# Projection prologue: first key projection reordered chunk by chunk, context and key-weight splitting interleaved with the first layernorm, earlier x load, PE warm-up

A Trainium2 kernel in raw Bass, reviewed for correctness before it was run.

## The reference

~~~python
import numpy as np
import jax
import jax.numpy as jnp
def _softmax(x, axis=-1):
    return jax.nn.softmax(x, axis=axis)
def _gelu(x):
    return jax.nn.gelu(x, approximate=True)
def _silu(x):
    return jax.nn.silu(x)
def _sigmoid(x):
    return jax.nn.sigmoid(x)
def _layernorm(x, axis=-1, eps=1e-05):
    m = jnp.mean(x, axis=axis, keepdims=True)
    v = jnp.var(x, axis=axis, keepdims=True)
    return (x - m) / jnp.sqrt(v + eps)
def _scatter_add(tgt, idx, src, axis=0):
    return tgt.at[idx].add(src)
def _segment_sum(src, seg, n):
    return jax.ops.segment_sum(src, seg, n)
kernel_name = 'mk_xattn_ffn_d1_seqx_r2_e8336a'
def setup_inputs(seed: int=0):
    np.random.seed(seed)
    _w = jnp.asarray
    def _rec_inputs():
        import jax
        import jax.numpy as jnp
        _rk = jax.random.key(seed)
        x = 7.22e-05 + 1 * jax.random.normal(jax.random.fold_in(_rk, 1), (8, 512, 512), jnp.float32)
        _lenS = 512 - jax.random.randint(jax.random.fold_in(_rk, 7), (8,), 0, max(1, 512 // 4) + 1, jnp.int32)
        _lenS2 = 512 - jax.random.randint(jax.random.fold_in(_rk, 8), (8,), 0, max(1, 512 // 4) + 1, jnp.int32)
        _ctx_1024P = jax.random.normal(jax.random.fold_in(_rk, 11), (8, 16, 512), jnp.float32)
        _ctx_1024c = jax.random.dirichlet(jax.random.fold_in(_rk, 511), 0.3 * jnp.ones((16,), jnp.float32), (8, 512))
        _ctx_1024t = jnp.einsum('bsk,bkd->bsd', _ctx_1024c, _ctx_1024P)
        _ctx_1024t = _ctx_1024t * jax.lax.rsqrt(jnp.mean(jnp.square(_ctx_1024t)) + 1e-12) * 0.953939
        ctx_1024 = 4.13588e-05 + 0.999923 * (_ctx_1024t + 0.3 * jax.random.normal(jax.random.fold_in(_rk, 611), (8, 512, 512), jnp.float32))
        fside_1x16xSxS2_0 = 7.48737e-07 + 0.100011 * jax.random.normal(jax.random.fold_in(_rk, 13), (1, 16, 512, 512), jnp.float32)
        _validS = jnp.arange(512)[None, :] < _lenS[:, None]
        _validS2 = jnp.arange(512)[None, :] < _lenS2[:, None]
        _causal = jnp.tril(jnp.ones((512, 512), dtype=bool))
        mask_Bx1xSxS2_ik1 = jnp.where(jnp.broadcast_to(_validS2[:, None, None, :], (8, 1, 512, 512)), 1, 0).astype(jnp.int32)
        return (x, ctx_1024, fside_1x16xSxS2_0, mask_Bx1xSxS2_ik1)
    x, ctx_1024, fside_1x16xSxS2_0, mask_Bx1xSxS2_ik1 = _rec_inputs()
    def _L0_xattn_setup():
        import jax, jax.numpy as jnp
        import numpy as np
        B, S, D, H = (4, 1024, 512, 16)
        DK = D // H
        def _split_heads(x):
            b, s, _ = x.shape
            return x.reshape(b, s, H, DK).transpose(0, 2, 1, 3)
        key = jax.random.key(seed)
        ks = jax.random.split(key, 14)
        scale = 1.0 / np.sqrt(D)
        inp = {'Q': jax.random.normal(ks[0], (B, S, D), jnp.float32), 'K': jax.random.normal(ks[1], (B, S, D), jnp.float32), 'V': jax.random.normal(ks[2], (B, S, D), jnp.float32), 'mask': jax.random.randint(ks[3], (B, 1, S, S), 0, 2, jnp.int32), 'attn_bias': jax.random.normal(ks[4], (1, H, S, S), jnp.float32) * 0.1, 'Wq': jax.random.normal(ks[5], (D, D), jnp.float32) * scale, 'bq': jnp.zeros((D,), jnp.float32), 'Wk': jax.random.normal(ks[6], (D, D), jnp.float32) * scale, 'bk': jnp.zeros((D,), jnp.float32), 'Wv': jax.random.normal(ks[7], (D, D), jnp.float32) * scale, 'bv': jnp.zeros((D,), jnp.float32), 'Wo': jax.random.normal(ks[8], (D, D), jnp.float32) * scale, 'bo': jnp.zeros((D,), jnp.float32)}
        return inp
    _L0_xattn_all = _L0_xattn_setup()
    _L0_xattn_in = {k: v for k, v in _L0_xattn_all.items() if k in ('Wq', 'bq', 'Wk', 'bk', 'Wv', 'bv', 'Wo', 'bo')}
    del _L0_xattn_all
    def _L0_ffn_setup():
        import jax, jax.numpy as jnp
        import numpy as np
        TAU = 10.0
        EPS = 1e-06
        TOP_K = 8
        def _layernorm(x, g, b):
            mu = jnp.mean(x, axis=-1, keepdims=True)
            var = jnp.var(x, axis=-1, keepdims=True)
            return (x - mu) * jax.lax.rsqrt(var + 1e-05) * g + b
        def _unit_rows(W):
            n = jnp.linalg.norm(W, axis=1, keepdims=True)
            return W / jnp.maximum(n, EPS)
        key = jax.random.key(seed)
        ks = jax.random.split(key, 5)
        D, NB, H = (512, 256, 2048)
        B, S = (4, 1024)
        x = jax.random.normal(ks[0], (B, S, D), dtype=jnp.float32)
        W1 = jax.random.normal(ks[1], (H, D), dtype=jnp.float32) * (1.0 / np.sqrt(D))
        W2 = jax.random.normal(ks[2], (D, H), dtype=jnp.float32) * (1.0 / np.sqrt(H))
        ln_g = jnp.ones((D,), jnp.float32)
        ln_b = jnp.zeros((D,), jnp.float32)
        router_W = jax.random.normal(ks[3], (NB, D), dtype=jnp.float32) * 0.01
        router_b = jnp.zeros((NB,), jnp.float32)
        raw_U = jax.random.normal(ks[4], (NB, D), dtype=jnp.float32) * 0.02
        raw_V = jax.random.normal(jax.random.fold_in(key, 7), (NB, D), dtype=jnp.float32) * 0.02
        gamma = jnp.ones((1, 1, D), jnp.float32) * 0.1
        return {'x': x, 'W1': W1, 'W2': W2, 'ln_g': ln_g, 'ln_b': ln_b, 'router_W': router_W, 'router_b': router_b, 'raw_U': raw_U, 'raw_V': raw_V, 'gamma': gamma}
    _L0_ffn_all = _L0_ffn_setup()
    _L0_ffn_in = {k: v for k, v in _L0_ffn_all.items() if k in ('W1', 'W2', 'ln_g', 'ln_b', 'router_W', 'router_b', 'raw_U', 'raw_V', 'gamma')}
    del _L0_ffn_all
    return {'x': x, 'ctx_1024': ctx_1024, 'fside_1x16xSxS2_0': fside_1x16xSxS2_0, 'mask_Bx1xSxS2_ik1': mask_Bx1xSxS2_ik1, 'L0_xattn_Wq': _L0_xattn_in['Wq'], 'L0_xattn_bq': _L0_xattn_in['bq'], 'L0_xattn_Wk': _L0_xattn_in['Wk'], 'L0_xattn_bk': _L0_xattn_in['bk'], 'L0_xattn_Wv': _L0_xattn_in['Wv'], 'L0_xattn_bv': _L0_xattn_in['bv'], 'L0_xattn_Wo': _L0_xattn_in['Wo'], 'L0_xattn_bo': _L0_xattn_in['bo'], 'L0_ffn_W1': _L0_ffn_in['W1'], 'L0_ffn_W2': _L0_ffn_in['W2'], 'L0_ffn_ln_g': _L0_ffn_in['ln_g'], 'L0_ffn_ln_b': _L0_ffn_in['ln_b'], 'L0_ffn_router_W': _L0_ffn_in['router_W'], 'L0_ffn_router_b': _L0_ffn_in['router_b'], 'L0_ffn_raw_U': _L0_ffn_in['raw_U'], 'L0_ffn_raw_V': _L0_ffn_in['raw_V'], 'L0_ffn_gamma': _L0_ffn_in['gamma']}
def reference(x, ctx_1024, fside_1x16xSxS2_0, mask_Bx1xSxS2_ik1, L0_xattn_Wq, L0_xattn_bq, L0_xattn_Wk, L0_xattn_bk, L0_xattn_Wv, L0_xattn_bv, L0_xattn_Wo, L0_xattn_bo, L0_ffn_W1, L0_ffn_W2, L0_ffn_ln_g, L0_ffn_ln_b, L0_ffn_router_W, L0_ffn_router_b, L0_ffn_raw_U, L0_ffn_raw_V, L0_ffn_gamma):
    import jax
    import jax.numpy as jnp
    def _L0_xattn_ref(Q, K, V, mask, attn_bias, Wq, bq, Wk, bk, Wv, bv, Wo, bo):
        import jax, jax.numpy as jnp
        import numpy as np
        B, S, D, H = (4, 1024, 512, 16)
        DK = D // H
        def _split_heads(x):
            b, s, _ = x.shape
            return x.reshape(b, s, H, DK).transpose(0, 2, 1, 3)
        q = _split_heads(Q @ Wq.T + bq)
        k = _split_heads(K @ Wk.T + bk)
        v = _split_heads(V @ Wv.T + bv)
        scores = jnp.einsum('bhqd,bhkd->bhqk', q, k) / jnp.sqrt(jnp.float32(DK))
        scores = jnp.where(mask == 0, jnp.float32(-1000000000.0), scores)
        scores = scores + attn_bias
        probs = jax.nn.softmax(scores, axis=-1)
        out = jnp.einsum('bhqk,bhkd->bhqd', probs, v)
        out = out.transpose(0, 2, 1, 3).reshape(Q.shape[0], Q.shape[1], D)
        return out @ Wo.T + bo
    def _L0_ffn_ref(x, W1, W2, ln_g, ln_b, router_W, router_b, raw_U, raw_V, gamma):
        import jax, jax.numpy as jnp
        import numpy as np
        TAU = 10.0
        EPS = 1e-06
        TOP_K = 8
        def _layernorm(x, g, b):
            mu = jnp.mean(x, axis=-1, keepdims=True)
            var = jnp.var(x, axis=-1, keepdims=True)
            return (x - mu) * jax.lax.rsqrt(var + 1e-05) * g + b
        def _unit_rows(W):
            n = jnp.linalg.norm(W, axis=1, keepdims=True)
            return W / jnp.maximum(n, EPS)
        B, S, D = x.shape
        x_flat = x.reshape(-1, D)
        r_raw = _layernorm(x_flat, ln_g, ln_b) @ router_W.T + router_b
        r = jnp.clip(r_raw, -TAU, TAU)
        alpha = jax.nn.softplus(r)
        phi, idx = jax.lax.top_k(alpha, TOP_K)
        S_sum = jnp.sum(phi, axis=-1, keepdims=True)
        Z = phi / (S_sum + EPS) * jnp.tanh(S_sum)
        U_sel = _unit_rows(raw_U)[idx]
        V_sel = _unit_rows(raw_V)[idx]
        h_lat = jnp.einsum('nd,nkd->nk', x_flat, U_sel)
        dyn = jnp.einsum('nk,nkd->nd', h_lat * Z, V_sel).reshape(B, S, D) * gamma
        static = (jax.nn.gelu(x_flat @ W1.T, approximate=False) @ W2.T).reshape(B, S, D)
        return static + dyn
    x = x + _L0_xattn_ref(_layernorm(x, axis=-1), ctx_1024, ctx_1024, mask_Bx1xSxS2_ik1, fside_1x16xSxS2_0, L0_xattn_Wq, L0_xattn_bq, L0_xattn_Wk, L0_xattn_bk, L0_xattn_Wv, L0_xattn_bv, L0_xattn_Wo, L0_xattn_bo)
    x = x + _L0_ffn_ref(_layernorm(x, axis=-1), L0_ffn_W1, L0_ffn_W2, L0_ffn_ln_g, L0_ffn_ln_b, L0_ffn_router_W, L0_ffn_router_b, L0_ffn_raw_U, L0_ffn_raw_V, L0_ffn_gamma)
    return x
_drawn_inputs = setup_inputs
def setup_inputs(seed=0):
    import zlib
    import numpy as np
    out = dict(_drawn_inputs(seed))
    spreads = {'L0_xattn_bq': (0.0, 0.443),
     'L0_xattn_bk': (0.0, 0.8),
     'L0_xattn_bv': (0.0, 0.1),
     'L0_xattn_bo': (0.0, 0.1),
     'L0_ffn_ln_g': (1.0, 0.6),
     'L0_ffn_ln_b': (0.0, 0.8),
     'L0_ffn_router_b': (0.0, 0.8),
     'L0_ffn_gamma': (0.10000000149011612, 0.6)}
    factors = {'fside_1x16xSxS2_0': 8.0, 'L0_ffn_router_W': 8.0, 'L0_ffn_raw_U': 8.0, 'L0_ffn_raw_V': 8.0}
    for name, (base, spread) in spreads.items():
        noise = np.random.default_rng([zlib.crc32(name.encode()), seed]).standard_normal(out[name].shape)
        drawn = base * np.exp(spread * noise) if base else spread * noise
        out[name] = jnp.asarray(drawn.astype(out[name].dtype))
    for name, factor in factors.items():
        out[name] = (out[name] * factor).astype(out[name].dtype)
    return out
~~~

## The kernel before

This version passed the check below.

Parts that the change does not touch are left out, as marked.

~~~python
from contextlib import ExitStack
import concourse.bass as bass
from concourse import mybir
P = 128
F32 = mybir.dt.float32
F32R = mybir.dt.float32r
I32 = mybir.dt.int32
ALU = mybir.AluOpType
ACT = mybir.ActivationFunctionType
AX_X = mybir.AxisListType.X
PASSES = ((0, 0), (0, 1), (1, 0))
B, S, D, H = 8, 512, 512, 16
DK = D // H
NT = S // P
NC = D // P
HG = P // DK
FF = 2048
NF = FF // P
NB = 256
NL = NB // P
LN_EPS = 1e-5
UNIT_EPS = 1e-6
TAU = 10.0
MASKED = 1.0e9
QSCALE = -1.0 / float(DK) ** 0.5
def build(nc, x, ctxT, bias, mask, WqT, bq, WkT, bk, WvT, bv, WoT, bo, W1T, W2T,
          ln_g, ln_b, rWT, rb, rawU, rawV, gamma, out):
    q_d, k_d = (nc.dram_tensor(n, (NC * B, P, S), F32, kind="Internal").ap() for n in ("q_d", "k_d"))
    v_d = nc.dram_tensor("v_d", (NC * B, S, P), F32, kind="Internal").ap()
    pos_d = nc.dram_tensor("pos_d", (B, S, S), F32, kind="Internal").ap()
    att_d = nc.dram_tensor("att_d", (NC * B, P, S), F32, kind="Internal").ap()
    wo_d = nc.dram_tensor("wo_d", (2, P, NC * D), F32, kind="Internal").ap()
    wf_d = nc.dram_tensor("wf_d", (NF, P, 4, D), F32, kind="Internal").ap()
    with ExitStack() as top:
        ident = top.enter_context(nc.sbuf_tensor("ident", [P, P], F32))
        ones = top.enter_context(nc.sbuf_tensor("ones", [P, P], F32))
        neg_half = top.enter_context(nc.sbuf_tensor("neg_half", [P, NT], F32))
        ahead = Ahead(nc, top)
        project(nc, ident, ones, neg_half, x, ctxT, mask, WqT, bq, WkT, bk, WvT, bv, W1T, W2T,
                q_d, k_d, v_d, pos_d, wf_d, bias, WoT, wo_d, ahead)
        kept = Kept(nc, top)
        attend(nc, ident, bias, q_d, k_d, v_d, pos_d, att_d, x, wo_d, bo, rawU, rawV, kept, ahead)
        blend(nc, ident, ones, neg_half, x, att_d, ln_g, ln_b, rWT, rb, gamma, wf_d, kept, ahead, out)
class Ahead:
    def __init__(self, nc, stack):
        def sb(name, shape):
            return stack.enter_context(nc.sbuf_tensor("h_" + name, shape, F32))
# ... lines 48 to 50 left out
        self.qk_in = [stack.enter_context(nc.semaphore(f"h_qk_in{n}")) for n in range(NT)]
        self.bias_in = [stack.enter_context(nc.semaphore(f"h_bias_in{n}")) for n in range(NT)]
        self.pos_in, self.q_out, self.wf_out = (
            stack.enter_context(nc.semaphore("h_" + n)) for n in ("pos_in", "q_out", "wf_out"))
class Kept:
    def __init__(self, nc, stack):
        def sb(name, shape, dt=F32):
            return stack.enter_context(nc.sbuf_tensor("k_" + name, shape, dt))
# ... lines 59 to 62 left out
        self.wo_in, self.lat_in, self.bo_in, self.x_in, self.att_in, self.xb_done = (
            stack.enter_context(nc.semaphore("k_" + n))
            for n in ("wo_in", "lat_in", "bo_in", "x_in", "att_in", "xb_done"))
        self.y_out = [stack.enter_context(nc.semaphore(f"k_y_out{n}")) for n in range(2)]
# ... lines 67 to 73 left out
def behind(g, j, lag, steps, rounds):
    if j - lag >= 0:
        return None if isinstance(g, int) and g == rounds else (g, j - lag)
    return None if isinstance(g, int) and g == 0 else (g - 1, j - lag + steps)
def walk_rounds(eng, step, last, steps, rounds):
    for g in range(rounds):
        for j in range(steps):
            step(g, j, True)
    for j in range(last):
        step(rounds, j, False)
def project(nc, ident, ones, neg_half, x, ctxT, mask, WqT, bq, WkT, bk, WvT, bv, W1T, W2T,
            q_d, k_d, v_d, pos_d, wf_d, bias, WoT, wo_d, ahead):
    NPJ = 3 * NC
    NPB = 4
    with ExitStack() as ctx:
        def sb(name, shape, dt=F32):
            return ctx.enter_context(nc.sbuf_tensor("p_" + name, shape, dt))
        def sem(name):
            return ctx.enter_context(nc.semaphore("p_" + name))
        q_s = sb("q_s", [P, NC, S])
        wf_h, wf_l = sb("wf_h", [P, 2, 2, D], F32R), sb("wf_l", [P, 2, 2, D], F32R)
        x_raw = sb("x_raw", [P, NT, D])
        c_raw = sb("c_raw", [P, NC, S])
        m_raw = sb("m_raw", [P, NT, S], I32)
        w_h = [sb(f"w{n}_h", [P, NC, D], F32R) for n in "qkv"]
        w_l = [sb(f"w{n}_l", [P, NC, D], F32R) for n in "qkv"]
        xn = sb("xn", [P, NT, D])
        xT_h, xT_l = sb("xT_h", [P, NC, S], F32R), sb("xT_l", [P, NC, S], F32R)
        cT_h, cT_l = sb("cT_h", [P, NC, S], F32R), sb("cT_l", [P, NC, S], F32R)
        k_s = sb("k_s", [P, NC, S])
        v_s = sb("v_s", [P, NT, D])
# ... lines 105 to 117 left out
        ps_t = ctx.enter_context(nc.psum_tensor("p_ps_t", [P, NC, S], F32))
        ps_j = ctx.enter_context(nc.psum_tensor("p_ps_j", [P, NPB, D], F32))
# ... lines 120 to 125 left out
        piece_in = [sem(f"piece_in{c}") for c in range(NC)]
        piece_high, piece_low = sem("piece_high"), sem("piece_low")
        pos_done, min_done, fac_done, diag_done = sem("pos_done"), sem("min_done"), sem("fac_done"), sem("diag_done")
        stats_done, mv_done, var_done, rstd_done, xn_done = (
# ... lines 130 to 134 left out
        wo_in, wo_high, wo_low, wo_out = sem("wo_in"), sem("wo_high"), sem("wo_low"), sem("wo_out")
        projected, bank_free = sem("projected"), sem("bank_free")
        k_done = sem("k_done")
        pos_out, k_out, q_out, v_out = sem("pos_out"), sem("k_out"), ahead.q_out, sem("v_out")
        passed = sem("passed")
        K_AT, V_AT, Q_AT = 0, NC, NC + NT
        NVQ = NT + NC
# ... lines 142 to 147 left out
        def _(sp):
# ... lines 149 to 155 left out
            sp.sem_inc(wf_out, 64)
            def load_x(b):
                sp.dma_start(x_raw[:, :, :], tokens(x[b])).then_inc(x_in, 16)
            def load_c(b):
                sp.dma_start(c_raw[:, :, :], tokens(ctxT[b])).then_inc(c_in, 16)
            def load_m(b):
                sp.dma_start(m_raw[:, :, :], tokens(mask[b])).then_inc(m_in, 16)
# ... lines 163 to 177 left out
            def load_ahead(part):
                if part == 0:
# ... lines 180 to 185 left out
                    sp.wait_ge(k_out, 16 * (NT + 1))
                else:
                    for n in (2 * part - 2, 2 * part - 1):
                        sp.dma_start(ahead.q[:, n, :], q_d[n]).then_inc(ahead.qk_in[n], 16)
                        sp.dma_start(ahead.k[:, n, :], k_d[n]).then_inc(ahead.qk_in[n], 16)
            def body(b, more):
# ... lines 192 to 196 left out
                if more:
                    need(sp, cT_low, b)
                    if b == 0:
                        sp.wait_ge(piece_low, 2 * NC)
                    load_c(b + 1)
                    sp.wait_ge(xn_done, NT * (b + 1))
                    load_x(b + 1)
                sp.wait_ge(k_done, NC * (b + 1))
                store_qk(b, k_s, k_d, k_out)
# ... lines 206 to 209 left out
                if b == 0:
                    sp.wait_ge(wo_low, 1)
                    store_wo()
                    load_ff(b)
                sp.wait_ge(bank_free, NPB + NVQ * b + NT)
                for c in range(NC):
                    sp.dma_start(tokens(v_d[B * c + b]), v_s[:, :, c * P:(c + 1) * P]).then_inc(v_out, 16)
                if more:
                    sp.wait_ge(bank_free, NPB + NVQ * (b + 1))
                    store_qk(b, q_s, q_d, q_out)
                else:
                    for c in range(NC):
                        if c == NC // 2:
                            sp.wait_ge(wf_low, b + 1)
                            store_ff(b)
                        sp.wait_ge(bank_free, NPB + NVQ * b + NT + c + 1)
                        sp.dma_start(q_d[B * c + b], q_s[:, c, :]).then_inc(q_out, 16)
                if more:
                    sp.wait_ge(wf_low, b + 1)
                    store_ff(b)
            for c in range(NC):
                sp.dma_start(xn[:, c, :], tokens(WkT)[:, c, :]).then_inc(piece_in[c], 16)
                sp.dma_start(c_raw[:, c, :], tokens(ctxT[0])[:, c, :]).then_inc(piece_in[c], 16)
            load_x(0)
            sp.dma_start(bq_c[:, :], bq).then_inc(small_in, 16)
            sp.dma_start(bk_c[:, :], bk).then_inc(small_in, 16)
            sp.dma_start(bv_r[:, :], bv.rearrange("(a n) -> a n", a=1).broadcast_to([P, D])).then_inc(small_in, 16)
            load_weight(0)
            load_weight(1)
            sp.wait_ge(w_low, 1)
            load_m(0)
            sp.dma_start(wf[:, :, :, :].rearrange("p f i n -> p (f i) n"), tokens(WoT)).then_inc(wo_in, 16)
            walk(sp, body)
            sp.wait_ge(pos_out, 16 * (B + 1))
            sp.wait_ge(k_out, 16 * (B + 1))
            sp.wait_ge(v_out, 16 * NC * (B + 1))
        @block.gpsimd
        def _(pool):
            pool.memset(ident[:, :], 0.0).then_inc(consts_zeroed, 1)
            pool.memset(ones[:, :], 1.0).then_inc(consts_made, 1)
            pool.memset(neg_half[:, :], -0.5).then_inc(consts_made, 1)
            pool.wait_ge(consts_zeroed, 1)
            pool.affine_select(out=ident[:, :], in_=ident[:, :], compare_op=ALU.not_equal, fill=1.0, base=0,
                               pattern=[[-1, P]], channel_multiplier=1).then_inc(consts_made, 1)
            pool.wait_ge(consts_made, 3)
            def root(b):
                pool.wait_ge(var_done, b + 1)
                pool.tensor_tensor(out=rstd[:, :], in0=var_e[:, :], in1=neg_half[:, :], op=ALU.pow) \
                    .then_inc(rstd_done, 1)
            def body(b, more):
                if b != 1:
                    root(b)
                if b == 0:
                    pool.wait_ge(wo_high, 1)
                    pool.tensor_tensor(out=wf_l[:, :, :, :], in0=wf[:, :, :, :], in1=wf_h[:, :, :, :].bitcast(F32),
                                       op=ALU.subtract).then_inc(wo_low, 1)
                    root(1)
                pool.wait_ge(wf_high, b + 1)
                if b == 0:
                    pool.wait_ge(wo_out, 32)
                pool.tensor_tensor(out=wf_l[:, :, :, :], in0=wf[:, :, :, :], in1=wf_h[:, :, :, :].bitcast(F32),
                                   op=ALU.subtract).then_inc(wf_low, 1)
            walk(pool, body)
        @block.vector
        def _(dve):
            dve.sem_inc(bank_free, NPB)
            def weight_low(k):
                n, raw, _, _ = staging[k]
                dve.wait_ge(w_high, k + 1)
                dve.tensor_tensor(out=w_l[n][:, :, :], in0=raw, in1=w_h[n][:, :, :].bitcast(F32),
                                  op=ALU.subtract).then_inc(w_low, 1)
            def context_low(b):
                dve.wait_ge(cT_high, b)
                dve.tensor_tensor(out=cT_l[:, :, :], in0=c_raw[:, :, :], in1=cT_h[:, :, :].bitcast(F32),
                                  op=ALU.subtract).then_inc(cT_low, 1)
            def body(b, more):
                dve.wait_ge(x_in, 16 * b + 16)
                for t in range(NT):
                    dve.bn_stats(stats[:, t, :], x_raw[:, t, :]).then_inc(stats_done, 1)
                dve.wait_ge(stats_done, NT * (b + 1))
                gate(dve, passed)
                for t in range(NT):
                    dve.bn_aggr(mv[:, t, :], stats[:, t, :]).then_inc(mv_done, 1)
                dve.wait_ge(mv_done, NT * (b + 1))
                dve.tensor_scalar(var_e[:, :], mv[:, :, 1], LN_EPS, None, ALU.add).then_inc(var_done, 1)
                dve.wait_ge(rstd_done, b + 1)
                for t in range(NT):
                    dve.tensor_scalar(xn[:, t, :], x_raw[:, t, :], mv[:, t, 0:1], rstd[:, t:t + 1],
                                      ALU.subtract, ALU.mult).then_inc(xn_done, 1)
                if b == 0:
                    weight_low(0)
                for c in range(NC):
                    dve.wait_ge(xT_high, NC * b + c + 1)
                    dve.tensor_tensor(out=xT_l[:, c, :], in0=ps_t[:, c, :], in1=xT_h[:, c, :].bitcast(F32),
                                      op=ALU.subtract).then_inc(xT_low, 1)
                if b == 0:
                    weight_low(1)
                    dve.wait_ge(w_low, 2)
                dve.wait_ge(m_in, 16 * b + 16)
                dve.wait_ge(pos_out, 16 * (b + 1))
                dve.tensor_scalar(pos[:, :, :], m_raw[:, :, :], 0.0, MASKED, ALU.is_equal, ALU.mult) \
                    .then_inc(pos_done, 1)
                dve.wait_ge(pos_done, b + 1)
                dve.tensor_reduce(pos_min[:, :], pos[:, :, :], AX_X, ALU.min).then_inc(min_done, 1)
                dve.wait_ge(min_done, b + 1)
                dve.tensor_scalar(q_fac[:, :], pos_min[:, :], 0.0, None, ALU.is_equal).then_inc(fac_done, 1)
                dve.wait_ge(fac_done, b + 1)
                for t in range(NT):
                    dve.tensor_scalar(fac_diag[:, t, :], ident[:, :], q_fac[:, t:t + 1], None, ALU.mult) \
                        .then_inc(diag_done, 1)
                for t in range(NT):
                    n = V_AT + t
                    dve.wait_ge(projected, NPJ * b + n + 1)
                    if t == 0:
                        dve.wait_ge(v_out, 16 * NC * (b + 1))
                    dve.tensor_tensor(out=v_s[:, t, :], in0=ps_j[:, n % NPB, :], in1=bv_r[:, :], op=ALU.add) \
                        .then_inc(bank_free, 1)
                if more:
                    context_low(b + 1)
                dve.wait_ge(fac_row_done, b + 1)
                for c in range(NC):
                    n = Q_AT + c
                    dve.wait_ge(projected, NPJ * b + n + 1)
                    if c == 0:
                        dve.wait_ge(q_out, 16 * (b + 1))
                    dve.scalar_tensor_tensor(out=q_s[:, c, :], in0=ps_j[:, n % NPB, :], scalar=bq_c[:, c:c + 1],
                                             in1=fac_row[:, :], op0=ALU.add, op1=ALU.mult) \
                        .then_inc(bank_free, 1)
            for c in range(NC):
                dve.wait_ge(piece_high, 2 * c + 1)
                dve.tensor_tensor(out=w_l[1][:, c, :], in0=xn[:, c, :], in1=w_h[1][:, c, :].bitcast(F32),
                                  op=ALU.subtract).then_inc(piece_low, 1)
                dve.wait_ge(piece_high, 2 * c + 2)
                dve.tensor_tensor(out=cT_l[:, c, :], in0=c_raw[:, c, :], in1=cT_h[:, c, :].bitcast(F32),
                                  op=ALU.subtract).then_inc(piece_low, 1)
            dve.wait_ge(consts_made, 3)
            dve.tensor_copy(ones_r[:, :], ones[:, :]).then_inc(diag_done, 1)
            dve.wait_ge(small_in, 48)
            walk(dve, body)
        @block.scalar
        def _(act):
            def weight_high(k):
                n, raw, loaded, _ = staging[k]
                act.wait_ge(loaded, 16)
                act.activation(w_h[n][:, :, :], raw, ACT.Copy).then_inc(w_high, 1)
            def context_high(b):
                act.wait_ge(c_in, 16 * b)
                act.activation(cT_h[:, :, :], c_raw[:, :, :], ACT.Copy).then_inc(cT_high, 1)
            def body(b, more):
                if b == 0:
                    weight_high(0)
                act.wait_ge(k_out, 16 * (b + 1))
                for c in range(NC):
                    n = K_AT + c
                    act.wait_ge(projected, NPJ * b + n + 1)
                    act.activation(k_s[:, c, :], ps_j[:, n % NPB, :], ACT.Identity, bias=bk_c[:, c:c + 1]) \
                        .then_inc(k_done, 1)
                for c in range(NC):
                    act.wait_ge(x_turned, NC * b + c + 1)
                    act.activation(xT_h[:, c, :], ps_t[:, c, :], ACT.Copy).then_inc(xT_high, 1)
                if b == 0:
                    weight_high(1)
                    act.wait_ge(wo_in, 16)
                    act.activation(wf_h[:, :, :, :], wf[:, :, :, :], ACT.Copy).then_inc(wo_high, 1)
                if more:
                    act.wait_ge(projected, NPJ * b + V_AT + NT)
                    context_high(b + 1)
                act.wait_ge(fac_turned, b + 1)
                act.activation(fac_row[:, :], ps_t[:, 0, :], ACT.Copy, scale=QSCALE).then_inc(fac_row_done, 1)
                act.wait_ge(wf_in, 64 * (b + 1))
                act.wait_ge(wf_out, 64 * (b + 1))
                act.wait_ge(wo_out, 32)
                act.activation(wf_h[:, :, :, :], wf[:, :, :, :], ACT.Copy).then_inc(wf_high, 1)
            for c in range(NC):
                act.wait_ge(piece_in[c], 32)
                act.activation(w_h[1][:, c, :], xn[:, c, :], ACT.Copy).then_inc(piece_high, 1)
                act.activation(cT_h[:, c, :], c_raw[:, c, :], ACT.Copy).then_inc(piece_high, 1)
            act.wait_ge(small_in, 48)
            walk(act, body)
        @block.tensor
        def _(pe):
            pe.wait_ge(consts_made, 3)
            def body(b, more):
                def product(n, pairs):
                    if n < V_AT:
                        pe.wait_ge(bank_free, NVQ * b + n + 1)
                    elif n < Q_AT:
                        pe.wait_ge(k_done, NC * b + n - V_AT + 1)
                    else:
                        pe.wait_ge(bank_free, NPB + NVQ * b + n - Q_AT + 1)
                    for k, (w, m) in enumerate(pairs):
                        if b == 0 and n == K_AT and k % len(PASSES) == 0:
                            pe.wait_ge(piece_low, 2 * (k // len(PASSES)) + 2)
                        last = pe.matmul(ps_j[:, n % NPB, :], w, m, start=k == 0, stop=k == len(pairs) - 1)
                    last.then_inc(projected, 1)
                def features(w, a, c):
                    cs = slice(c * P, (c + 1) * P)
                    return [(w[m][:, k, cs], a[n][:, k, :]) for k in range(NC) for m, n in PASSES]
                need(pe, cT_low, b)
                for c in range(NC):
                    product(K_AT + c, features((w_h[1], w_l[1]), (cT_h, cT_l), c))
                pe.wait_ge(xn_done, NT * (b + 1))
                for c in range(NC):
                    if c == 0:
                        need(pe, fac_row_done, b)
                    for t in range(NT):
                        last = pe.transpose(ps_t[:, c, t * P:(t + 1) * P], xn[:, t, c * P:(c + 1) * P],
                                            ident[:, :])
                    last.then_inc(x_turned, 1)
                pe.wait_ge(w_low, 1)
                for t in range(NT):
                    ts = slice(t * P, (t + 1) * P)
                    product(V_AT + t, [(a[:, k, ts], w[:, k, :]) for k in range(NC)
                                       for a, w in ((cT_h, w_h[2]), (cT_h, w_l[2]), (cT_l, w_h[2]))])
                pe.wait_ge(diag_done, NT * (b + 1) + 1)
                pe.wait_ge(xT_low, NC * b + 1)
                pe.matmul(ps_t[:, 0, :], ones_r[:, :], fac_diag[:, :, :].rearrange("p t n -> p (t n)"),
                          start=True, stop=True).then_inc(fac_turned, 1)
                pe.wait_ge(w_low, 2)
                pe.wait_ge(xT_low, NC * (b + 1))
                for c in range(NC):
                    product(Q_AT + c, features((w_h[0], w_l[0]), (xT_h, xT_l), c))
            walk(pe, body)
def attend(nc, ident, bias, q_d, k_d, v_d, pos_d, att_d, x, wo_d, bo, rawU, rawV, kept, ahead):
    NG = 4
    GQ = NT
    QR = NG * GQ
    TR = QR * HG
    ROUNDS = NC * B // NG
    NN = 4
    HALF = S // 2
    BANK = (0, 1, 0, 2)
    DVE_NBM = (1, 5, 7, 11)
    with ExitStack() as ctx:
        def sb(name, shape, dt=F32):
            return ctx.enter_context(nc.sbuf_tensor("a_" + name, shape, dt))
        def sem(name):
            return ctx.enter_context(nc.semaphore("a_" + name))
# ... lines 448 to 459 left out
        ps_s = ctx.enter_context(nc.psum_tensor("a_ps_s", [P, HG, S], F32))
        ps_t = ctx.enter_context(nc.psum_tensor("a_ps_t", [P, 3, S], F32))
        ps_o = ctx.enter_context(nc.psum_tensor("a_ps_o", [P, HALF], F32))
# ... lines 463 to 473 left out
        passed = sem("passed")
        def pos_rows(j, qt, end):
            return ahead.pos[:, qt:end, :] if j == 0 else pos_more[:, j - 1, qt:end, :]
        def bias_rows(i, end, qt):
            return ahead.bias[:, i:end, :] if qt == 0 else bias_more[:, i:end, qt - 1, :]
        def wait_bias(eng, hg, qt):
            eng.wait_ge(*((ahead.bias_in[qt], 16) if hg == 0 else (bias_in[qt], 16 * hg)))
        def lagged(g, j, lag):
            return behind(g, j, lag, QR, ROUNDS)
        def half_end(g, j, lag):
            at = lagged(g, j, lag)
            return at if at and at[1] % 2 == 1 else None
        def group(at):
            return NG * at[0] + at[1] // GQ
# ... lines 488 to 495 left out
        def count(owns, at, i):
            own = sum(owns(jj, ii) for jj in range(QR) for ii in range(HG))
            here = sum(owns(jj, ii) for jj in range(at[1] + 1) for ii in range(HG if jj < at[1] else i + 1))
            return own * at[0] + here
        def tiles(at):
# ... lines 501 to 503 left out
        def _(sp):
# ... lines 505 to 514 left out
            def before(g, j):
                return (g, j - 1) if j else (g - 1, NG - 1)
            sp.sem_inc(y_out[0], 16)
            sp.sem_inc(y_out[1], 16)
# ... lines 519 to 527 left out
            sp.wait_ge(ahead.wf_out, 64 * (B + 1))
            def round_of(g, first):
                for j in range(NG):
                    sp.wait_ge(summed, TR * g + HG * GQ * (j + 1))
                    load_pos(g + 1, j)
                    load_qk(g + 1, j)
                    if not (first and j == 0):
                        pg, pj = before(g, j)
                        n = NG * pg + pj
# ... lines 537 to 544 left out
            sp.dma_start(kept.bo_r[:, :], bo.rearrange("(a n) -> a n", a=1).broadcast_to([P, D])).then_inc(kept.bo_in, 16)
            round_of(0, True)
            for g in range(1, ROUNDS - 1):
                round_of(g, False)
# ... lines 549 to 557 left out
        def _(pool):
# ... lines 559 to 562 left out
            def step(hg, g, j, half):
# ... lines 564 to 568 left out
                n = HG - nbm_by_dve(j, HG - 1)
                for first, end in ((0, n),) if g + j else ((i, i + 1) for i in range(n)):
                    pool.wait_ge(turned, tiles((g, j)) + end)
                    pool.tensor_tensor(out=t_s[:, j % NN, first:end, :],
                                       in0=pos_rows(b, qt, qt + 1).broadcast_to([P, end - first, S]),
                                       in1=bias_rows(first, end, qt), op=ALU.subtract).then_inc(nbm_pool, end - first)
            halves = B // NG
            for hg in range(NC):
# ... lines 577 to 589 left out
        def _(pe):
            pe.sem_inc(turned, NN * HG)
            def step(g, j, more):
                if more:
# ... lines 594 to 600 left out
                    for i in range(HG):
                        rows = slice(i * DK, (i + 1) * DK)
                        pe.matmul(ps_s[:, i, :], q[rows, b, qt * P:(qt + 1) * P], k[rows, b, :],
                                  start=True, stop=True).then_inc(scored, 1)
                def turn(at, i):
                    if i == 0:
                        need(pe, kept_act, 2 * quad(at))
                    elif i == 2:
                        pe.wait_ge(kept_act, 2 * quad(at) + 1)
                    else:
                        need(pe, kept_dve, 2 * quad(at) - 2 + (i + 1) // 2)
                    pe.wait_ge(exped, tiles(at) + i + 1)
                    for kt in range(NT):
                        last = pe.transpose(ps_t[:, BANK[i], kt * P:(kt + 1) * P],
                                            t_s[:, at[1] % NN, i, kt * P:(kt + 1) * P], ident[:, :])
                    last.then_inc(turned, 1)
                def weigh(at, kt):
# ... lines 618 to 629 left out
                def spread(at):
                    pe.wait_ge(cols_spread, half(at) + 1)
                    pe.wait_ge(summed, tiles((g, j)) + 1 if more else TR * ROUNDS)
                    for n in range(2):
                        last = pe.transpose(ps_s[:, 0, n * P:(n + 1) * P],
                                            r_cols[:, at[1] // 2 % 2, n, :, :].rearrange("p h k -> p (h k)"), ident[:, :])
                    last.then_inc(rows_turned, 1)
                at = lagged(g, j, 1)
# ... lines 638 to 653 left out
        def keep_tile(at, i):
            j = at[1]
            return (pT[:, j % GQ // 2, i, :, j % 2 * P:(j % 2 + 1) * P],
                    ps_t[:, BANK[i], :].rearrange("p (k n) -> p k n", k=NT))
        def half_free(eng, at):
            if at[1] % 2 == 0:
                need(eng, weighed, 2 * NT * group(at) + NT * (at[1] % GQ // 2) - NT)
        @block.vector
        def _(dve):
            def take_bias(g, j):
                b, qt, i = j // GQ, j % GQ, HG - 1
                if b == 0:
                    wait_bias(dve, g // (B // NG), qt)
                dve.tensor_tensor(out=ps_s[:, i:i + 1, :], in0=ps_s[:, i:i + 1, :], in1=bias_rows(i, i + 1, qt), op=ALU.subtract) \
                    .then_inc(nbm_dve, 1)
                dve.wait_ge(pos_in[b], 16 * g + 16)
                dve.wait_ge(turned, tiles((g, j)) + i + 1)
                dve.wait_ge(nbm_dve, count(nbm_by_dve, (g, j), i))
            def row_min(g, j, i):
                dve.wait_ge(scored, tiles((g, j)) + i + 1)
                if nbm_by_dve(j, i):
                    take_bias(g, j)
                    added = pos_rows(j // GQ, j % GQ, j % GQ + 1)
                else:
                    dve.wait_ge(nbm_pool, count(lambda j, i: not nbm_by_dve(j, i), (g, j), i))
                    added = t_s[:, j % NN, i:i + 1, :]
# ... lines 680 to 741 left out
def blend(nc, ident, ones, neg_half, x, att_d, ln_g, ln_b, rWT, rb, gamma, wf_d, kept, ahead, out):
    LAG = 2
    NG = 4
    NW = 4
    TURNS = NC + NL
    with ExitStack() as ctx:
        def sb(name, shape, dt=F32):
            return ctx.enter_context(nc.sbuf_tensor("n_" + name, shape, dt))
        def sem(name):
            return ctx.enter_context(nc.semaphore("n_" + name))
# ... lines 752 to 779 left out
        ps_m = ctx.enter_context(nc.psum_tensor("n_ps_m", [P, 2, S], F32))
        ps_h = ctx.enter_context(nc.psum_tensor("n_ps_h", [P, 2, S], F32))
        ps_y = ctx.enter_context(nc.psum_tensor("n_ps_y", [P, NT, D], F32))
# ... lines 783 to 809 left out
        ADD_AT = 5
        O_AT = (6, 7)
        Z_AT = 9
        R_AT = (10, 11, 12)
        FIRST_R = 2
        def h_step(b):
            return 7 if b == 0 else 1
        def att_halves(m):
            return [a[:, 1, :, :] for a in zT] if m == 0 else [a[:, :, :] for a in aT]
        def z_bank(m, c):
            return ps_y[:, c, :] if m == 0 else ps_m[:, c % 2, :]
        def walk(eng, body):
            for b in range(B):
                body(b, b % 2, b < B - 1)
        def block_before(b, f, lag):
            if f >= lag:
                return b, f - lag
            return None if isinstance(b, int) and b == 0 else (b - 1, f - lag + NF)
        block = ctx.enter_context(nc.Block())
        @block.sync
        def _(sp):
# ... lines 831 to 837 left out
            def load_att(b):
                sp.dma_start(az[:, :, :], att_d.rearrange("(c b) p n -> b p c n", c=NC)[b]).then_inc(att_in, 16)
            def load_x(b, p):
                sp.dma_start(x1[:, p, :, :], tokens(x[b])).then_inc(x_in, 16)
            def store(b, p):
# ... lines 843 to 852 left out
            sp.wait_ge(lat_unit, 2 * NL)
            load_x(1, 1)
            for f in range(NW):
                load_w1(f, f)
                load_w2(f, f)
            def body(b, p, more):
# ... lines 859 to 864 left out
                for f in range(NF):
# ... lines 866 to 873 left out
                    if f == 4 and more and not (isinstance(b, int) and b == 0):
                        sp.wait_ge(y_out, 16 * b)
                        load_x(b + 1, 1 - p)
            walk(sp, body)
            for t in range(NT):
# ... lines 879 to 882 left out
        def _(pool):
# ... lines 884 to 906 left out
            def body(b, p, more):
                for f in range(NF):
                    n = NF * b + f
                    pool.wait_ge(g_high, n + 1)
                    pool.tensor_tensor(out=g_l[:, f % NG, :], in0=g_f[:, f % NG, :], in1=g_h[:, f % NG, :].bitcast(F32),
                                       op=ALU.subtract).then_inc(g_low, 1)
                    if more and b > 0 and f == ADD_AT:
                        add_bo(b + 1, 1 - p, range(NT))
# ... lines 915 to 918 left out
        def _(dve):
            def split(n, hi, lo, src):
                dve.tensor_copy(hi, src).then_inc(w_high, 1)
                dve.wait_ge(w_high, n + 1)
                dve.tensor_tensor(out=lo, in0=src, in1=hi.bitcast(F32), op=ALU.subtract).then_inc(w_low, 1)
            def att_low(m):
                hi, lo = att_halves(m)
                for c in range(NC):
                    dve.wait_ge(a_high, NC * m + c + 1)
                    dve.tensor_tensor(out=lo[:, c, :], in0=az[:, c, :], in1=hi[:, c, :].bitcast(F32),
                                      op=ALU.subtract).then_inc(a_low, 1)
            def residual(m, p, tiles):
                for t in tiles:
                    dve.wait_ge(xb_done, NT * m + t + 1)
                    dve.wait_ge(o_ready, NT * m + t + 1)
                    mixed = ps_y[:, t, :] if m == 0 else ps_m[:, t % 2, :]
                    dve.tensor_tensor(out=x1[:, p, t, :], in0=mixed, in1=x1[:, p, t, :], op=ALU.add) \
                        .then_inc(o_read, 1)
# ... lines 937 to 946 left out
            def normalise(m, p):
                dve.wait_ge(rstd_done, m + 1)
                for t in range(NT):
                    dve.tensor_scalar(az[:, t, :], x1[:, p, t, :], mv[:, t, 0:1], rstd[:, t:t + 1],
                                      ALU.subtract, ALU.mult).then_inc(z_done, 1)
            def low(n, src, dst, src_high):
                dve.wait_ge(t_high, n)
                dve.tensor_tensor(out=dst, in0=src, in1=src_high.bitcast(F32),
                                  op=ALU.subtract).then_inc(t_low, 1)
            def z_lows(m, p):
                for c in range(NC):
# ... lines 958 to 982 left out
            def weigh(m):
                dve.wait_ge(w_done, m + 1)
                dve.scalar_tensor_tensor(out=w[:, :, :], in0=w[:, :, :], scalar=-1.0, in1=u[:, :, :],
                                         op0=ALU.add, op1=ALU.subtract).then_inc(al_done, 1)
                dve.wait_ge(al_done, 3 * m + 1)
                dve.scalar_tensor_tensor(out=w[:, :, :], in0=rc[:, :, :], scalar=0.0, in1=w[:, :, :],
                                         op0=ALU.max, op1=ALU.subtract).then_inc(al_done, 1)
                dve.wait_ge(al_done, 3 * m + 2)
                dve.wait_ge(ln_done, m + 1)
# ... lines 992 to 1028 left out
            for c in range(NC):
                dve.tensor_scalar(b_cols[:, c, :], ones[:, :], b_c[:, c:c + 1], None, ALU.mult).then_inc(g_scaled, 1)
            for c in range(NC):
                dve.tensor_scalar(rc[:, c, :], rw_f[:, c, :], g_c[:, c:c + 1], None, ALU.mult).then_inc(g_scaled, 1)
# ... lines 1033 to 1049 left out
            for c in range(NC):
                dve.tensor_tensor(out=rc[:, c, :], in0=rc[:, c, :], in1=g_mean, op=ALU.subtract) \
                    .then_inc(g_centred, 1)
            residual(1, 1, (2, 3))
# ... lines 1054 to 1198 left out
        def _(pe):
            def turn(src, c, bank):
                for t in range(NT):
                    last = pe.transpose(bank[:, t * P:(t + 1) * P], src[:, t, c * P:(c + 1) * P], ident[:, :])
                last.then_inc(turned, 1)
            def sums(dst, a, w_, t, chunks, start=True, stop=True):
                passes = [(a[m][:, k, t * P:(t + 1) * P], w_[n][:, k, :]) for k in range(chunks) for m, n in PASSES]
                for n, (stationary, moving) in enumerate(passes):
                    last = pe.matmul(dst, stationary, moving, start=start and n == 0, stop=stop and n == len(passes) - 1)
# ... lines 1208 to 1342 left out
INPUTS = ("x", "ctxT", "bias", "mask", "WqT", "bq", "WkT", "bk", "WvT", "bv", "WoT", "bo", "W1T", "W2T",
          "ln_g", "ln_b", "rWT", "rb", "rawU", "rawV", "gamma")
def kernel(x, ctx_1024, fside_1x16xSxS2_0, mask_Bx1xSxS2_ik1, L0_xattn_Wq, L0_xattn_bq, L0_xattn_Wk, L0_xattn_bk,
# ... lines 1346 to 1362 left out
    for name in INPUTS:
        a = np.ascontiguousarray(given[name])
        arrays["in_" + name] = a
        aps.append(nc.dram_tensor("in_" + name, a.shape, mybir.dt.from_np(a.dtype), kind="ExternalInput").ap())
    out = nc.dram_tensor("out_x", (B, S, D), F32, kind="ExternalOutput").ap()
# ... lines 1368 to 1371 left out
~~~

## The change

The change shortens the start of the projection phase. Batch 0 of `x` is requested after two of the four weight/context chunks, and the Vector engine computes the first layernorm statistics before it splits the last two chunks. The Tensor engine runs eight small matmuls as a warm-up. It then accumulates the four key products of batch 0 chunk by chunk across four PSUM banks, so that it can start as soon as the first chunk is split.

~~~diff
--- before.py
+++ after.py
@@ -229,9 +229,10 @@
                     store_ff(b)
             for c in range(NC):
                 sp.dma_start(xn[:, c, :], tokens(WkT)[:, c, :]).then_inc(piece_in[c], 16)
                 sp.dma_start(c_raw[:, c, :], tokens(ctxT[0])[:, c, :]).then_inc(piece_in[c], 16)
-            load_x(0)
+                if c == 1:
+                    load_x(0)
             sp.dma_start(bq_c[:, :], bq).then_inc(small_in, 16)
             sp.dma_start(bk_c[:, :], bk).then_inc(small_in, 16)
             sp.dma_start(bv_r[:, :], bv.rearrange("(a n) -> a n", a=1).broadcast_to([P, D])).then_inc(small_in, 16)
             load_weight(0)
@@ -272,8 +273,16 @@
             walk(pool, body)
         @block.vector
         def _(dve):
             dve.sem_inc(bank_free, NPB)
+            def pieces(first, end):
+                for c in range(first, end):
+                    dve.wait_ge(piece_high, 2 * c + 1)
+                    dve.tensor_tensor(out=w_l[1][:, c, :], in0=xn[:, c, :], in1=w_h[1][:, c, :].bitcast(F32),
+                                      op=ALU.subtract).then_inc(piece_low, 1)
+                    dve.wait_ge(piece_high, 2 * c + 2)
+                    dve.tensor_tensor(out=cT_l[:, c, :], in0=c_raw[:, c, :], in1=cT_h[:, c, :].bitcast(F32),
+                                      op=ALU.subtract).then_inc(piece_low, 1)
             def weight_low(k):
                 n, raw, _, _ = staging[k]
                 dve.wait_ge(w_high, k + 1)
                 dve.tensor_tensor(out=w_l[n][:, :, :], in0=raw, in1=w_h[n][:, :, :].bitcast(F32),
@@ -291,8 +300,10 @@
                 for t in range(NT):
                     dve.bn_aggr(mv[:, t, :], stats[:, t, :]).then_inc(mv_done, 1)
                 dve.wait_ge(mv_done, NT * (b + 1))
                 dve.tensor_scalar(var_e[:, :], mv[:, :, 1], LN_EPS, None, ALU.add).then_inc(var_done, 1)
+                if b == 0:
+                    pieces(NC // 2, NC)
                 dve.wait_ge(rstd_done, b + 1)
                 for t in range(NT):
                     dve.tensor_scalar(xn[:, t, :], x_raw[:, t, :], mv[:, t, 0:1], rstd[:, t:t + 1],
                                       ALU.subtract, ALU.mult).then_inc(xn_done, 1)
@@ -334,15 +345,9 @@
                         dve.wait_ge(q_out, 16 * (b + 1))
                     dve.scalar_tensor_tensor(out=q_s[:, c, :], in0=ps_j[:, n % NPB, :], scalar=bq_c[:, c:c + 1],
                                              in1=fac_row[:, :], op0=ALU.add, op1=ALU.mult) \
                         .then_inc(bank_free, 1)
-            for c in range(NC):
-                dve.wait_ge(piece_high, 2 * c + 1)
-                dve.tensor_tensor(out=w_l[1][:, c, :], in0=xn[:, c, :], in1=w_h[1][:, c, :].bitcast(F32),
-                                  op=ALU.subtract).then_inc(piece_low, 1)
-                dve.wait_ge(piece_high, 2 * c + 2)
-                dve.tensor_tensor(out=cT_l[:, c, :], in0=c_raw[:, c, :], in1=cT_h[:, c, :].bitcast(F32),
-                                  op=ALU.subtract).then_inc(piece_low, 1)
+            pieces(0, NC // 2)
             dve.wait_ge(consts_made, 3)
             dve.tensor_copy(ones_r[:, :], ones[:, :]).then_inc(diag_done, 1)
             dve.wait_ge(small_in, 48)
             walk(dve, body)
@@ -388,8 +393,22 @@
             walk(act, body)
         @block.tensor
         def _(pe):
             pe.wait_ge(consts_made, 3)
+            for _ in range(8):
+                pe.matmul(ps_t[:, 0, 0:P], ones[:, :], ident[:, :], start=True, stop=True)
+            def first_keys():
+                for k in range(NC):
+                    pe.wait_ge(piece_low, 2 * k + 2)
+                    for c in range(NC):
+                        if k == 0:
+                            pe.wait_ge(bank_free, c + 1)
+                        for m, n in PASSES:
+                            last = pe.matmul(ps_j[:, c, :], (w_h[1], w_l[1])[m][:, k, c * P:(c + 1) * P],
+                                             (cT_h, cT_l)[n][:, k, :], start=k == 0 and m + n == 0,
+                                             stop=k == NC - 1 and m == 1)
+                        if k == NC - 1:
+                            last.then_inc(projected, 1)
             def body(b, more):
                 def product(n, pairs):
                     if n < V_AT:
                         pe.wait_ge(bank_free, NVQ * b + n + 1)
@@ -397,18 +416,19 @@
                         pe.wait_ge(k_done, NC * b + n - V_AT + 1)
                     else:
                         pe.wait_ge(bank_free, NPB + NVQ * b + n - Q_AT + 1)
                     for k, (w, m) in enumerate(pairs):
-                        if b == 0 and n == K_AT and k % len(PASSES) == 0:
-                            pe.wait_ge(piece_low, 2 * (k // len(PASSES)) + 2)
                         last = pe.matmul(ps_j[:, n % NPB, :], w, m, start=k == 0, stop=k == len(pairs) - 1)
                     last.then_inc(projected, 1)
                 def features(w, a, c):
                     cs = slice(c * P, (c + 1) * P)
                     return [(w[m][:, k, cs], a[n][:, k, :]) for k in range(NC) for m, n in PASSES]
                 need(pe, cT_low, b)
-                for c in range(NC):
-                    product(K_AT + c, features((w_h[1], w_l[1]), (cT_h, cT_l), c))
+                if b == 0:
+                    first_keys()
+                else:
+                    for c in range(NC):
+                        product(K_AT + c, features((w_h[1], w_l[1]), (cT_h, cT_l), c))
                 pe.wait_ge(xn_done, NT * (b + 1))
                 for c in range(NC):
                     if c == 0:
                         need(pe, fac_row_done, b)
~~~

## The check

The check is the build for the chip, then a run in the instruction-level simulator with its race detector on. The run must end, and the outputs must be finite and agree with the reference within bounds. The ways it can end:

A. it passes
B. a data race: two accesses to the same memory (SBUF, PSUM or DRAM) that nothing orders, a PSUM bank conflict among them
C. a semaphore race: a wait that different increments can meet, or an increment or clear that is not ordered with a wait and can change what the wait sees
D. deadlock or hang: instructions wait on each other for ever, whether the build finds the cycle, the simulator stops, or the run times out
E. NaN or inf turns up in an output or on the way
F. wrong values: finite, but they differ from the reference by more than the check allows
G. a read of memory that was never written or still holds another tile's data, or an access out of bounds
H. the build refuses the kernel: no space, an operand or instruction that the hardware rules do not allow, or a check of the builder such as low-precision accumulation
I. the chip stops the program with an error

## The review, before the run

**First key products.** `first_keys` waits `piece_low >= 2*k+2`. DVE still increments in the order w_l0, cT_l0, w_l1, cT_l1, and so on, reaching 8. Each DVE piece first waits for `piece_high`, so the high halves are covered too. The start flag is true only for k=0, pass (0,0). The stop flag is true only for k=3, pass (1,0). Each output gets 12 matmuls in the old order, so the numerics do not change.

**PSUM groups.** Four groups are open at once, but `ps_j[:, c, :]` is 512 fp32, one 2 KiB bank each. By the Trainium skill's PSUM page, a start flag clears bits only in its own bank, so the groups do not disturb each other. `bank_free` starts at 4 and the waits are for 1 to 4. `projected` gets four increments in order c=0..3, which is what ACT's `NPJ * b + n + 1` expects. ACT reads bank c only after that bank's last matmul.

**Warm-up.** The eight matmuls read `ones` and `ident` after `consts_made >= 3` and write `ps_t[:, 0, 0:P]`. Nobody reads that before PE's own transposes overwrite it and raise `x_turned`. These are writes in order on PE.

**Deadlock.** ACT makes all eight `piece_high` increments from `piece_in` alone. DVE needs `x_in`, `small_in` and its own statistics before `pieces(2, 4)`, and none of the visible ones depends on PE. `gate(dve, passed)` is not shown, but no visible engine increments `passed`. SP's first wait visible in the prologue is `w_low >= 1`, which DVE reaches after `xn`, without PE. No cycle appears.

**Loads.** `x_raw` has no earlier user, so the earlier `load_x(0)` is safe. `c_raw` is reloaded only after `piece_low >= 2 * NC`.

**The `xn` buffer, the least trustworthy place.** At the start `xn` stages WkT, and the first normalisation then overwrites it. ACT's reads are closed by `piece_high`. DVE's own reads are the issue.

- Before: all four pieces ran first, then `bn_stats` and the self-waits `dve.wait_ge(stats_done, ...)` and `dve.wait_ge(mv_done, ...)`. A later DVE completion had been observed before `xn` was written. `rstd_done` also followed from a `var_done` raised after the pieces.
- Now: `var_done` is raised before `pieces(NC // 2, NC)`. Pool can therefore raise `rstd_done` without those pieces having finished. The `piece_high` waits inside come from ACT, which does not wait for DVE here.
- After the subtraction reading `xn[:, 2, :]` and the one reading `xn[:, 3, :]`, DVE waits only for more `piece_high` and `rstd_done >= 1`. It then issues `dve.tensor_scalar(xn[:, t, :], ...)` for t=2 and t=3. No semaphore orders those writes after the reads. `piece_low` counts these reads, among the other subtractions in `pieces`, and DVE never waits on it.
- `xn[:, 0, :]` and `xn[:, 1, :]` remain covered by the `stats_done` wait.

Would a write after a read on one engine be reported? The in-order datapath would probably give right values. However, the Vector engine page warns that program order does not secure a dependence between adjacent operations (measured for read after write). The kernel itself guards what looks like the same pattern: after `weight_low(1)` it has `dve.wait_ge(w_low, 2)` before writing `pos`. Only DVE increments `w_low`, so that self-wait makes sense only if the staged weight lies in memory DVE is about to overwrite. That suggests the detector demands such waits. The missing counterpart is `dve.wait_ge(piece_low, 2 * NC)` before the `xn` loop.

**Other.** Shapes, dtypes and bounds are those of existing operands, and nothing unwritten is read.

A 0.36, B 0.56, C 0.02, D 0.02, E 0.005, F 0.01, G 0.01, H 0.01, I 0.005

Forecast: B

## The result

The version failed with a data race.

~~~text
RaceCondition: Single-core race (core 0)
WRITE(p_xn) without proper synchronization with prior op READ(p_xn) which is DVE instruction #15, but this WRITE is only synchronized with DVE instructions through #14.
Prior Instruction I-375 : DVE TensorTensor wait:S[p_piece_high]>=5 out=[dt.float32r@p_wk_l_set+1024:[[2048, 128], [1, 512]]] in=[dt.float32@p_xn_set+1024:[[2048, 128], [1, 512]], dt.float32@p_wk_h_set+1024:[[2048, 128], [1, 512]]] op=AluOpType.subtract  update:S[p_piece_low]++1
Current Instruction I-385 : DVE TensorScalarPtr out=[dt.float32@p_xn_set+1024:[[2048, 128], [1, 512]]] in=[dt.float32@p_x_raw_set+1024:[[2048, 128], [1, 512]], dt.float32@p_mv_set+4:[[8, 128], [1, 1]], dt.float32@p_rstd_set+2:[[4, 128], [1, 1]]] op0=AluOpType.subtract reverse0=False op1=AluOpType.mult reverse1=False apply_transpose=False is_tensor_scalar_addr=False is_scalar_tensor_tensor=False is_tensor_tensor_scan=False negate_second_output=False  update:S[p_xn_done]++1
~~~

## The repair

A later version passed the same check. Against the failing version:

~~~diff
--- before.py
+++ after.py
@@ -298,18 +298,20 @@
                 dve.wait_ge(stats_done, NT * (b + 1))
                 gate(dve, passed)
                 for t in range(NT):
                     dve.bn_aggr(mv[:, t, :], stats[:, t, :]).then_inc(mv_done, 1)
                 dve.wait_ge(mv_done, NT * (b + 1))
                 dve.tensor_scalar(var_e[:, :], mv[:, :, 1], LN_EPS, None, ALU.add).then_inc(var_done, 1)
                 if b == 0:
                     pieces(NC // 2, NC)
                 dve.wait_ge(rstd_done, b + 1)
+                if b == 0:
+                    dve.wait_ge(piece_low, 2 * NC)
                 for t in range(NT):
                     dve.tensor_scalar(xn[:, t, :], x_raw[:, t, :], mv[:, t, 0:1], rstd[:, t:t + 1],
                                       ALU.subtract, ALU.mult).then_inc(xn_done, 1)
                 if b == 0:
                     weight_low(0)
                 for c in range(NC):
                     dve.wait_ge(xT_high, NC * b + c + 1)
                     dve.tensor_tensor(out=xT_l[:, c, :], in0=ps_t[:, c, :], in1=xT_h[:, c, :].bitcast(F32),
                                       op=ALU.subtract).then_inc(xT_low, 1)
@@ -327,35 +329,36 @@
                 dve.wait_ge(fac_done, b + 1)
                 for t in range(NT):
                     dve.tensor_scalar(fac_diag[:, t, :], ident[:, :], q_fac[:, t:t + 1], None, ALU.mult) \
                         .then_inc(diag_done, 1)
                 for t in range(NT):
                     n = V_AT + t
                     dve.wait_ge(projected, NPJ * b + n + 1)
                     if t == 0:
                         dve.wait_ge(v_out, 16 * NC * (b + 1))
+                        if b == 0:
+                            dve.wait_ge(small_in, 48)
                     dve.tensor_tensor(out=v_s[:, t, :], in0=ps_j[:, n % NPB, :], in1=bv_r[:, :], op=ALU.add) \
                         .then_inc(bank_free, 1)
                 if more:
                     context_low(b + 1)
                 dve.wait_ge(fac_row_done, b + 1)
                 for c in range(NC):
                     n = Q_AT + c
                     dve.wait_ge(projected, NPJ * b + n + 1)
                     if c == 0:
                         dve.wait_ge(q_out, 16 * (b + 1))
                     dve.scalar_tensor_tensor(out=q_s[:, c, :], in0=ps_j[:, n % NPB, :], scalar=bq_c[:, c:c + 1],
                                              in1=fac_row[:, :], op0=ALU.add, op1=ALU.mult) \
                         .then_inc(bank_free, 1)
             pieces(0, NC // 2)
             dve.wait_ge(consts_made, 3)
             dve.tensor_copy(ones_r[:, :], ones[:, :]).then_inc(diag_done, 1)
-            dve.wait_ge(small_in, 48)
             walk(dve, body)
         @block.scalar
         def _(act):
             def weight_high(k):
                 n, raw, loaded, _ = staging[k]
                 act.wait_ge(loaded, 16)
                 act.activation(w_h[n][:, :, :], raw, ACT.Copy).then_inc(w_high, 1)
             def context_high(b):
                 act.wait_ge(c_in, 16 * b)
@@ -392,28 +395,31 @@
             act.wait_ge(small_in, 48)
             walk(act, body)
         @block.tensor
         def _(pe):
             pe.wait_ge(consts_made, 3)
             for _ in range(8):
                 pe.matmul(ps_t[:, 0, 0:P], ones[:, :], ident[:, :], start=True, stop=True)
             def first_keys():
                 for k in range(NC):
-                    pe.wait_ge(piece_low, 2 * k + 2)
-                    for c in range(NC):
-                        if k == 0:
-                            pe.wait_ge(bank_free, c + 1)
-                        for m, n in PASSES:
+                    for f, (m, n) in enumerate(PASSES):
+                        if m + n == 0:
+                            pe.wait_ge(piece_high, 2 * k + 2)
+                        else:
+                            pe.wait_ge(piece_low, 2 * k + (1 if m else 2))
+                        for c in range(NC):
+                            if k == 0 and f == 0:
+                                pe.wait_ge(bank_free, c + 1)
                             last = pe.matmul(ps_j[:, c, :], (w_h[1], w_l[1])[m][:, k, c * P:(c + 1) * P],
-                                             (cT_h, cT_l)[n][:, k, :], start=k == 0 and m + n == 0,
-                                             stop=k == NC - 1 and m == 1)
-                        if k == NC - 1:
-                            last.then_inc(projected, 1)
+                                             (cT_h, cT_l)[n][:, k, :], start=k == 0 and f == 0,
+                                             stop=k == NC - 1 and f == len(PASSES) - 1)
+                            if k == NC - 1 and f == len(PASSES) - 1:
+                                last.then_inc(projected, 1)
             def body(b, more):
                 def product(n, pairs):
                     if n < V_AT:
                         pe.wait_ge(bank_free, NVQ * b + n + 1)
                     elif n < Q_AT:
                         pe.wait_ge(k_done, NC * b + n - V_AT + 1)
                     else:
                         pe.wait_ge(bank_free, NPB + NVQ * b + n - Q_AT + 1)
                     for k, (w, m) in enumerate(pairs):
~~~

## Which parts matter

Each of these was run through the same check:

- only the part of the repair at lines 307 to 307 (from `for t in range(NT):`) of the failing version: passed the check
- only the part of the repair at lines 336 to 336 (from `dve.tensor_tensor(out=v_s[:, t, :], in0=ps_j[:, n % NPB, :], in1=bv_r[`) of the failing version: failed with a data race, as before
- only the part of the repair at lines 352 to 352 (from `dve.wait_ge(small_in, 48)`) of the failing version: failed with a data race, as before
- only the part of the repair at lines 401 to 410 (from `pe.wait_ge(piece_low, 2 * k + 2)`) of the failing version: failed with a data race, as before

## Why

In batch 0 the buffer `xn` has two uses on the Vector engine. First it stages WkT, whose chunk c is read by the subtraction that fills `w_l[1][:, c, :]` inside `pieces`. Then the normalisation loop overwrites it tile by tile through `dve.tensor_scalar(xn[:, t, :], ...)`.

The failing version put `pieces(NC // 2, NC)` between the `var_e` instruction, which raises `var_done`, and `dve.wait_ge(rstd_done, b + 1)`. The reads of chunks 2 and 3 therefore come after the last instruction whose completion DVE learns of before it writes `xn`.

The numbers in the message follow from counting DVE compute instructions from 1, leaving out waits and `sem_inc`:

- `pieces(0, NC // 2)`: #1 to #4.
- `tensor_copy` into `ones_r`: #5.
- four `bn_stats`: #6 to #9.
- four `bn_aggr`: #10 to #13.
- `tensor_scalar` into `var_e`, which increments `var_done`: #14.
- the c = 2 subtraction that reads `xn[:, 2, :]`: #15.

The body of `gate` is left out; the count fits if it adds no compute instruction.

The prior instruction waits for `p_piece_high` >= 5, which is 2*2 + 1, so c = 2. The current instruction writes `p_xn` from element 1024, which is 2 * 512, so t = 2. Pool raises `rstd_done` after waiting for `var_done`. The wait on `rstd_done` thus proves DVE's work only through #14, as the tool says. The `piece_high` waits inside `pieces` prove that ACT's instructions finished, and nothing about DVE's own reads. `piece_low`, which every DVE subtraction in `pieces` raises, was waited on by PE and SP but not by DVE.

Tiles 0 and 1 are safe because their reads are among #1 to #4. Tile 3 is exposed in the same way, since its read is #17. The tool stopped at tile 2.

In the version before, all four pieces ran ahead of the statistics. The waits on `stats_done`, `mv_done` and `rstd_done` then covered every DVE read of the staged weight.

The cure is the pair of lines after the `rstd_done` wait:

`if b == 0:` / `dve.wait_ge(piece_low, 2 * NC)`

In the printed code only the DVE pieces increment `piece_low`, eight times in all. The value 8 can therefore be met only when all of these reads have completed. The run with this part alone passed. It adds a real ordering on the completion of the reads, so it is not merely a way to quiet the check.

The other parts are unrelated to the fault. Two of them move `dve.wait_ge(small_in, 48)` from before the walk to just before the first use of `bv_r`. The third reorders `first_keys` by pass and lets the high-by-high products wait on `piece_high`. Each of these alone failed with the same data race.

The evidence does not settle what values the race would have produced. The tool stopped at the ordering fault and no comparison of outputs is shown for the failing version.

## On a chip

Harm on a chip is unlikely but not excluded: in code order five DVE instructions lie between the read of chunk 2 and the write of tile 2, and four between those for chunk 3 and tile 3, all in one in-order stream. The Trainium skill's page "VectorE: DVE Perf Modes" measures stale data only for a read after a write, which one intervening operation already removes, and gives no measurement of a write by one instruction after a read by an earlier one. No chip run is shown, so this rests on that page and on the code.

## The review in hindsight

The review was right, and gave the fault its letter, its tiles and its repair. The deciding step was: "Now: `var_done` is raised before `pieces(NC // 2, NC)`. Pool can therefore raise `rstd_done` without those pieces having finished." It asked what each remaining wait proves about DVE's own progress, found that `piece_high` comes from ACT, and noticed that DVE never waits on `piece_low`. The wait it proposed, `dve.wait_ge(piece_low, 2 * NC)` before the `xn` loop, is the part that passed when run alone.

It also correctly separated tiles 0 and 1 from tiles 2 and 3. The main doubt, whether the detector reports a write after a read on one engine, was answered, with 0.36 still left on a pass, by analogy with `dve.wait_ge(w_low, 2)` before the write of `pos`. That was an inference, because the staging table is left out, and the run bore out its conclusion about the detector.

## What to carry to other kernels

When instructions are moved later on an engine, list every buffer they read that is overwritten afterwards. For each, find the wait before the overwrite, and check which instruction of that engine it proves complete: a round trip through another engine proves nothing about instructions issued after the one that started it. The checker here demands such an ordering even when reader and writer sit on the same engine. A semaphore that the moved instructions themselves raise, such as `piece_low`, is a candidate to wait on; check that the value waited for cannot be reached before all of them have completed.
